# A change to a kernel

A Trainium2 kernel in Tile for eight cores. Each change is traced through the code before it is run; then its result is given, and at the end why.

## The inputs

From the reference program:

~~~python
kernel_name = 'mk_seq_preln_d1_jaxref_r8_ee266e'
~~~

The reference program's inputs, by name, type and shape, before any split over the cores:

~~~text
L0_attn_x: bfloat16 [16, 256, 256]
L0_attn_w_q_down: bfloat16 [192, 256]
L0_attn_q_norm_w: bfloat16 [192]
L0_attn_w_q_nope: bfloat16 [2048, 192]
L0_attn_w_q_rope: bfloat16 [1024, 192]
L0_attn_w_kv_down: bfloat16 [64, 256]
L0_attn_kv_norm_w: bfloat16 [64]
L0_attn_w_k_nope: bfloat16 [2048, 64]
L0_attn_w_v_up: bfloat16 [2048, 64]
L0_attn_w_k_rope: bfloat16 [64, 256]
L0_attn_w_o: bfloat16 [256, 2048]
L0_ffn_up_kernel: bfloat16 [256, 1024]
L0_ffn_up_bias: bfloat16 [1024]
L0_ffn_down_kernel: bfloat16 [1024, 256]
L0_ffn_down_bias: bfloat16 [256]
~~~

## The kernel

This version passes the check below. Lines that stand in the diff are not repeated here, as marked.

~~~python
import numpy as np
import ml_dtypes
import concourse.bass as bass
import concourse.tile as tile
from concourse import mybir
from concourse.kernels.custom_comms.mesh import tile_mesh_allgather_device
ALL = ("core_a", "core_b", "hbm")
GROUPS = [list(range(8))]
F32 = mybir.dt.float32
BF = mybir.dt.bfloat16
I32 = mybir.dt.int32
U16 = mybir.dt.uint16
AF = mybir.ActivationFunctionType
OP = mybir.AluOpType
AX = mybir.AxisListType
SHIFT = 55.0
SCALE = 192.0 ** -0.5
def input_shard_spec():
    return {
        "L0_attn_x": (ALL, None, None),
        "L0_attn_w_v_up": (ALL, None),
        "L0_attn_w_o": (None, ALL),
        "L0_ffn_up_kernel": (None, ALL),
        "L0_ffn_down_kernel": (ALL, None),
    }
def _tables():
    inv = 1.0 / 10000.0 ** (np.arange(0, 64, 2, dtype=np.float32) / 64.0)
    fr = np.arange(256, dtype=np.float32)[:, None] * inv[None, :]
    cos, sin = np.cos(fr), np.sin(fr)
# ... lines 30 to 44 stand in the diff
        tc.psum_pool(name="ps_s", bufs=2) as ps_s,
        tc.psum_pool(name="ps_o", bufs=2) as ps_o,
        tc.psum_pool(name="ps_m", bufs=2) as ps_m,
# ... lines 48 to 214 stand in the diff
        scl = C([128, 16], F32, "scl")
# ... lines 216 to 242 stand in the diff
            wt_[:].rearrange("p a b -> p (a b)").bitcast(U16),
            0x8000,
            g4[:].rearrange("p a b -> p (a b)").bitcast(U16),
# ... lines 246 to 352 stand in the diff
                pu = psm([128, 2, 256], F32, "pu")
                for i in range(2):
# ... lines 355 to 367 stand in the diff
            eng = nc.sync if r % 2 else nc.scalar
            eng.dma_start(
                out=out[2 * r:2 * r + 2, :, :].rearrange("b (s p) h -> p (b s) h", p=128),
                in_=yall[:, r, :].rearrange("p (t h) -> p t h", t=4),
            )
~~~

## The check

Each version is built for the chip and then run in the instruction-level simulator with its race detector on. The run must end, and the outputs must be finite and agree with the reference within bounds. A version can fail by a data race, a semaphore race, a deadlock, NaN or inf, wrong values, a read of memory that it has not written, or a refusal by the build. The simulator fills memory that was never written with NaN and refuses most reads of bytes that still belong to an earlier tile. Tile gives a tile its slot at its first write; tiles of one tag take their slots in the order in which the code first writes them, while other ready work may be reordered; a deadlock over slots is found when the kernel is built.

## Change 1, to the kernel above

~~~diff
--- before.py
+++ after.py
@@ -30,15 +30,16 @@
     q = np.stack([np.tile(cos.T, (4, 1)), np.tile(sin.T, (4, 1))], axis=1)
     k = np.stack([cos.reshape(2, 128, 32), sin.reshape(2, 128, 32)], axis=0)
     k = k.transpose(2, 1, 0, 3)
-    return q.astype(ml_dtypes.bfloat16), np.ascontiguousarray(k).astype(np.float32)
+    k = np.ascontiguousarray(k).astype(np.float32).reshape(128, 128)
+    first = np.concatenate([np.eye(128).astype(ml_dtypes.bfloat16).view(np.float32), k], axis=1)
+    return np.ascontiguousarray(first), q.astype(ml_dtypes.bfloat16)
 def kernel(tc, ins, outs):
     nc = tc.nc
     out = outs[0]
     x = ins["L0_attn_x"]
-    qtab_np, ktab_np = _tables()
+    cst_np, qtab_np = _tables()
+    cst_d = nc.inline_tensor(cst_np, name="cst")
     qtab_d = nc.inline_tensor(qtab_np, name="qtab")
-    ktab_d = nc.inline_tensor(ktab_np, name="ktab")
-    ident_d = nc.inline_tensor(np.eye(128).astype(ml_dtypes.bfloat16), name="ident")
     with (
         tc.sbuf_pool(name="const", bufs=1) as cp,
         tc.sbuf_pool(name="work", bufs=2) as wk,
@@ -48,167 +49,228 @@
     ):
         def C(shape, dt, name):
             return cp.tile(shape, dt, name=name)
-        ident = C([128, 128], BF, "ident")
+        def psm(shape, dt, name):
+            return ps_m.tile(shape, dt, name=name, tag="m")
+        cst = C([128, 192], F32, "cst")
+        ident = cst[:, 0:64].bitcast(BF)
+        ktab = cst[:, 64:192].rearrange("p (t c d) -> p t c d", t=2, c=2)
         x_sb = C([128, 4, 256], BF, "x_sb")
-        nat0 = C([128, 256], BF, "nat0")
-        nat1 = C([64, 256], BF, "nat1")
-        nat2 = C([128, 256], BF, "nat2")
-        wq = C([128, 16, 192], BF, "wq")
-        wk_ = C([128, 16, 64], BF, "wk_")
+        natq = C([96, 2, 256], BF, "natq")
+        natk = C([128, 256], BF, "natk")
+        wq = C([128, 8, 2, 192], BF, "wq")
+        wk_ = C([128, 8, 2, 64], BF, "wk_")
         wr = C([128, 8, 192], BF, "wr")
         qtab = C([128, 2, 256], BF, "qtab_sb")
-        ktab = C([128, 2, 2, 32], F32, "ktab_sb")
-        vecs = C([12, 128], BF, "vecs")
+        nw = C([128, 256], BF, "nw")
+        upb = C([8, 128], BF, "upb")
         upw = C([128, 2, 128], BF, "upw")
         dnw = C([128, 256], BF, "dnw")
         wv = C([128, 2, 64], BF, "wv")
         wo = C([128, 2, 256], BF, "wo")
         dbias = C([128, 256], BF, "dbias")
+        def row(name, n):
+            return ins[name][:].rearrange("(a b) -> a b", a=1).broadcast_to([128, n])
         xr = x[:, :, :].rearrange("b (s p) h -> p (b s) h", p=128)
         nc.sync.dma_start(out=x_sb[:, 0:2, :], in_=xr[:, 0:2, :])
-        nc.scalar.dma_start(out=ident[:], in_=ident_d[:, :])
-        nc.sync.dma_start(out=nat0[:], in_=ins["L0_attn_w_q_down"][0:128, :])
-        nc.scalar.dma_start(out=nat1[:], in_=ins["L0_attn_w_q_down"][128:192, :])
-        nc.sync.dma_start(out=nat2[0:64, :], in_=ins["L0_attn_w_kv_down"][:, :])
-        nc.scalar.dma_start(out=nat2[64:128, :], in_=ins["L0_attn_w_k_rope"][:, :])
+        nc.scalar.dma_start(out=cst[:], in_=cst_d[:, :])
+        nc.sync.dma_start(out=natq[:], in_=ins["L0_attn_w_q_down"][:, :].rearrange("(a p) h -> p a h", p=96))
+        nc.sync.dma_start(out=natk[0:64, :], in_=ins["L0_attn_w_kv_down"][:, :])
+        nc.sync.dma_start(out=natk[64:128, :], in_=ins["L0_attn_w_k_rope"][:, :])
         nc.sync.dma_start(out=x_sb[:, 2:4, :], in_=xr[:, 2:4, :])
-        nc.gpsimd.dma_start(out=wq[:], in_=ins["L0_attn_w_q_nope"][:, :].rearrange("(h d) q -> d h q", d=128))
-        nc.scalar.dma_start(out=wk_[:], in_=ins["L0_attn_w_k_nope"][:, :].rearrange("(h d) q -> d h q", d=128))
-        nc.sync.dma_start(out=wr[:], in_=ins["L0_attn_w_q_rope"][:, :].rearrange("(j r) q -> r j q", r=128))
-        nc.scalar.dma_start(out=ktab[:], in_=ktab_d[:, :, :, :])
-        nc.scalar.dma_start(out=qtab[:], in_=qtab_d[:, :, :])
-        nc.gpsimd.memset(vecs[:], 0.0)
-        qn, kvn = ins["L0_attn_q_norm_w"], ins["L0_attn_kv_norm_w"]
-        nc.sync.dma_start(out=vecs[0:8, :], in_=ins["L0_ffn_up_bias"][:].rearrange("(a b) -> a b", a=8))
-        nc.sync.dma_start(out=vecs[8:9, :], in_=qn[0:128].rearrange("(a b) -> a b", a=1))
-        nc.sync.dma_start(out=vecs[9:10, 0:64], in_=qn[128:192].rearrange("(a b) -> a b", a=1))
-        nc.sync.dma_start(out=vecs[10:11, 0:64], in_=kvn[:].rearrange("(a b) -> a b", a=1))
-        nc.sync.dma_start(out=vecs[10:11, 64:128], in_=kvn[:].rearrange("(a b) -> a b", a=1))
-        nc.gpsimd.dma_start(out=upw[:], in_=ins["L0_ffn_up_kernel"][:, :].rearrange("(k p) f -> p k f", p=128))
-        nc.gpsimd.dma_start(out=dnw[:], in_=ins["L0_ffn_down_kernel"][:, :])
-        nc.gpsimd.dma_start(out=wv[:], in_=ins["L0_attn_w_v_up"][:, :].rearrange("(h v) l -> v h l", v=128))
-        nc.gpsimd.dma_start(out=wo[:], in_=ins["L0_attn_w_o"][:, :].rearrange("(k p) v -> p k v", p=128))
-        nc.gpsimd.dma_start(
-            out=dbias[:],
-            in_=ins["L0_ffn_down_bias"][:].rearrange("(a b) -> a b", a=1).broadcast_to([128, 256]),
-        )
+        nc.sync.dma_start(out=wr[:], in_=ins["L0_attn_w_q_rope"][:, :].rearrange("(r j) q -> r j q", j=8))
+        nc.sync.dma_start(out=nw[:, 0:192], in_=row("L0_attn_q_norm_w", 192))
+        nc.sync.dma_start(out=nw[:, 192:256], in_=row("L0_attn_kv_norm_w", 64))
+        nc.sync.dma_start(out=wq[:], in_=ins["L0_attn_w_q_nope"][:, :].rearrange("(h p e) q -> p h e q", p=128, e=2))
+        nc.sync.dma_start(out=wk_[:], in_=ins["L0_attn_w_k_nope"][:, :].rearrange("(h p e) q -> p h e q", p=128, e=2))
+        nc.sync.dma_start(out=qtab[:], in_=qtab_d[:, :, :])
+        nc.sync.dma_start(out=upw[:], in_=ins["L0_ffn_up_kernel"][:, :].rearrange("(k p) f -> p k f", p=128))
+        nc.sync.dma_start(out=dnw[:], in_=ins["L0_ffn_down_kernel"][:, :])
+        nc.sync.dma_start(out=wo[:], in_=ins["L0_attn_w_o"][:, :].rearrange("(k p) v -> p k v", p=128))
+        nc.sync.dma_start(out=wv[:], in_=ins["L0_attn_w_v_up"][:, :].rearrange("(h v) l -> v h l", v=128))
+        nc.sync.dma_start(out=upb[:], in_=ins["L0_ffn_up_bias"][:].rearrange("(a b) -> a b", a=8))
+        nc.sync.dma_start(out=dbias[:], in_=row("L0_ffn_down_bias", 256))
         nshift = C([128, 1], F32, "nshift")
         nc.vector.memset(nshift[:], -SHIFT)
-        eps5 = C([128, 1], F32, "eps5")
-        nc.vector.memset(eps5[:], 1e-5)
-        eps6 = C([128, 1], F32, "eps6")
-        nc.vector.memset(eps6[:], 1e-6)
         nhalf = C([128, 4], F32, "nhalf")
-        nc.vector.memset(nhalf[:], -0.5)
-        def psm(shape, dt, name):
-            return ps_m.tile(shape, dt, name=name, tag="m")
-        vps = psm([128, 12], BF, "vps")
-        nc.tensor.transpose(vps[:], vecs[:], ident[0:12, 0:12])
-        vcol = C([128, 12], F32, "vcol")
-        nc.vector.tensor_copy(vcol[:], vps[:])
-        kscale = C([128, 1], F32, "kscale")
-        nc.vector.memset(kscale[:], 1.0)
-        nc.vector.tensor_copy(kscale[64:128, :], vcol[64:128, 10:11])
-        wT = C([128, 2, 320], BF, "wT")
-        for kk in range(2):
-            p = psm([128, 320], BF, "wTp")
-            cs = slice(kk * 128, kk * 128 + 128)
-            nc.tensor.transpose(p[:, 0:128], nat0[:, cs], ident[:])
-            nc.tensor.transpose(p[:, 128:192], nat1[:, cs], ident[0:64, 0:64])
-            nc.tensor.transpose(p[:, 192:320], nat2[:, cs], ident[:])
-            nc.scalar.copy(wT[:, kk, :], p[:])
-        def ln_rows(src, dst_bf, eps_t, idx, use_pool):
-            st = wk.tile([128, 6], F32, name="st")
-            mv = wk.tile([128, 2], F32, name="mv")
-            rs = wk.tile([128, 1], F32, name="rs")
-            nc.vector.bn_stats(st[:], src)
-            nc.vector.bn_aggr(mv[:], st[:])
-            if use_pool:
-                t = wk.tile([128, 1], F32, name="lt")
-                nc.vector.tensor_scalar(t[:], mv[:, 1:2], 1e-5, None, op0=OP.add)
-                nc.gpsimd.tensor_tensor(rs[:], t[:], nhalf[:, 0:1], op=OP.pow)
-            else:
-                t = wk.tile([128, 1], F32, name="lt")
-                nc.scalar.activation(t[:], mv[:, 1:2], AF.Ln, bias=eps_t[:], scale=1.0)
-                nc.scalar.activation(rs[:], t[:], AF.Exp, scale=-0.5)
-            nc.vector.tensor_scalar(dst_bf, src, mv[:, 0:1], rs[:], op0=OP.subtract, op1=OP.mult)
+        nc.gpsimd.memset(nhalf[:], -0.5)
+        kt_tok = C([128, 4, 129], BF, "kt_tok")
+        nc.gpsimd.memset(kt_tok[:, :, 128:129], 1.0)
+        def rsqrt_cols(dst, src, n, eps):
+            nc.gpsimd.tensor_scalar(dst, src, eps, None, op0=OP.add)
+            nc.gpsimd.tensor_tensor(dst, dst, nhalf[:, 0:n], op=OP.pow)
+        st = C([128, 4, 6], F32, "st")
+        mv = C([128, 4, 2], F32, "mv")
+        rs1 = C([128, 4], F32, "rs1")
+        xn = C([128, 4, 256], BF, "xn")
         xnT = C([128, 2, 512], BF, "xnT")
         cqT0 = C([128, 512], BF, "cqT0")
         cqT1 = C([64, 512], BF, "cqT1")
         Kp = C([128, 512], BF, "Kp")
-        kt_tok = C([128, 4, 129], BF, "kt_tok")
-        nc.vector.memset(kt_tok[:, :, 128:129], 1.0)
-        for t in range(4):
-            ts = slice(t * 128, t * 128 + 128)
-            xn = wk.tile([128, 256], BF, name="xn")
-            ln_rows(x_sb[:, t, :], xn[:], eps5, t, False)
-            p = psm([128, 2, 128], BF, "xnTp")
-            for kk in range(2):
-                nc.tensor.transpose(p[:, kk, :], xn[:, kk * 128:kk * 128 + 128], ident[:])
-            nc.vector.tensor_copy(xnT[:, :, ts], p[:])
-            pr = psm([128, 320], F32, "pr")
-            for kk in range(2):
-                nc.tensor.matmul(pr[:], lhsT=xnT[:, kk, ts], rhs=wT[:, kk, :], start=(kk == 0), stop=(kk == 1))
-            ss = wk.tile([128, 2], F32, name="ss")
-            sl = wk.tile([128, 2], F32, name="sl")
-            rr = wk.tile([128, 2], F32, name="rr")
-            junk = wk.tile([128, 192], BF, name="junk")
-            nc.scalar.activation(junk[:], pr[:, 0:192], AF.Square, scale=192.0 ** -0.5, accum_out=ss[:, 0:1])
-            nc.scalar.activation(junk[:, 0:64], pr[:, 192:256], AF.Square, scale=0.125, accum_out=ss[:, 1:2])
-            nc.scalar.activation(sl[:], ss[:], AF.Ln, bias=eps6[:], scale=1.0)
-            nc.scalar.activation(rr[:], sl[:], AF.Exp, scale=-0.5)
-            cq = wk.tile([128, 192], BF, name="cq")
-            nc.vector.tensor_scalar(cq[:], pr[:, 0:192], rr[:, 0:1], None, op0=OP.mult)
-            nc.vector.tensor_scalar(kt_tok[:, t, 64:128], pr[:, 192:256], rr[:, 1:2], None, op0=OP.mult)
-            m1 = wk.tile([128, 2, 32], F32, name="m1")
-            m2 = wk.tile([128, 2, 32], F32, name="m2")
-            prk = pr[:, 256:320].rearrange("p (a d) -> p a d", a=2)
-            cosb = ktab[:, t % 2, 0:1, :].broadcast_to([128, 2, 32])
-            sinb = ktab[:, t % 2, 1:2, :].broadcast_to([128, 2, 32])
-            nc.vector.tensor_tensor(m1[:], prk, cosb, op=OP.mult)
-            nc.vector.tensor_tensor(m2[:], prk, sinb, op=OP.mult)
-            nc.vector.tensor_tensor(kt_tok[:, t, 0:32], m1[:, 0, :], m2[:, 1, :], op=OP.subtract)
-            nc.vector.tensor_tensor(kt_tok[:, t, 32:64], m1[:, 1, :], m2[:, 0, :], op=OP.add)
-            p2 = psm([128, 3, 128], BF, "p2")
-            nc.tensor.transpose(p2[:, 0, :], cq[:, 0:128], ident[:])
-            nc.tensor.transpose(p2[0:64, 1, :], cq[:, 128:192], ident[:])
-            nc.tensor.transpose(p2[:, 2, :], kt_tok[:, t, 0:128], ident[:])
-            nc.vector.tensor_copy(cqT0[:, ts], p2[:, 0, :])
-            nc.vector.tensor_copy(cqT1[:, ts], p2[0:64, 1, :])
-            nc.vector.tensor_scalar(Kp[:, ts], p2[:, 2, :], kscale[:], None, op0=OP.mult)
+        ss = C([128, 4, 2], F32, "ss")
+        rr = C([128, 4, 2], F32, "rr")
+        wT = C([128, 2, 320], BF, "wT")
+        junk = C([128, 192], BF, "junk")
+        def ln1(b):
+            for t in (2 * b, 2 * b + 1):
+                nc.vector.bn_stats(st[:, t, :], x_sb[:, t, :])
+                nc.vector.bn_aggr(mv[:, t, :], st[:, t, :])
+            rsqrt_cols(rs1[:, 2 * b:2 * b + 2], mv[:, 2 * b:2 * b + 2, 1], 2, 1e-5)
+            for t in (2 * b, 2 * b + 1):
+                nc.vector.tensor_scalar(xn[:, t, :], x_sb[:, t, :], mv[:, t, 0:1], rs1[:, t:t + 1], op0=OP.subtract, op1=OP.mult)
+        ln1(0)
+        for kk in range(2):
+            p = psm([128, 320], BF, "wTp")
+            cs = slice(kk * 128, kk * 128 + 128)
+            for a in range(2):
+                nc.tensor.transpose(p[:, a * 96:a * 96 + 96], natq[:, a, cs], ident[0:96, 0:96])
+            nc.tensor.transpose(p[:, 192:320], natk[:, cs], ident)
+            nc.scalar.copy(wT[:, kk, :], p[:])
+        ln1(1)
+        R0 = C([128, 2, 16, 4, 8], BF, "R0")
+        R1 = C([64, 2, 16, 4, 8], BF, "R1")
+        def rope_weights():
+            pb = ps_s.tile([128, 2, 8, 128], BF, name="pb", tag="s")
+            for j in range(8):
+                nc.tensor.transpose(pb[:, 0, j, :], wr[:, j, 0:128], ident)
+            for j in range(8):
+                nc.tensor.transpose(pb[0:64, 1, j, :], wr[:, j, 128:192], ident)
+            s0 = pb[:, 0, :, :].rearrange("p j (h a d) -> p a h d j", h=16, a=2)
+            s1 = pb[0:64, 1, :, :].rearrange("p j (h a d) -> p a h d j", h=16, a=2)
+            nc.scalar.copy(R0[:, 0], s0[:, 0])
+            nc.scalar.copy(R0[:, 1], s0[:, 1])
+            nc.scalar.copy(R1[:, 0], s1[:, 0])
+            nc.vector.tensor_copy(R1[:, 1], s1[:, 1])
+        def proj(b):
+            bs = slice(b * 256, b * 256 + 256)
+            T = (2 * b, 2 * b + 1)
+            p = psm([128, 2, 256], BF, "xnTp")
+            for i, t in enumerate(T):
+                for kk in range(2):
+                    nc.tensor.transpose(p[:, kk, i * 128:i * 128 + 128], xn[:, t, kk * 128:kk * 128 + 128], ident)
+            nc.scalar.copy(xnT[:, :, bs], p[:])
+            pr = ps_s.tile([128, 2, 512], F32, name="pr", tag="s")
+            for i, t in enumerate(T):
+                for kk in range(2):
+                    nc.tensor.matmul(pr[:, i, 0:320], lhsT=xnT[:, kk, t * 128:t * 128 + 128], rhs=wT[:, kk, :], start=(kk == 0), stop=(kk == 1))
+            for i, t in enumerate(T):
+                nc.scalar.activation(junk[:, 0:192], pr[:, i, 0:192], AF.Square, scale=192.0 ** -0.5, accum_out=ss[:, t, 0:1])
+                nc.scalar.activation(junk[:, 0:64], pr[:, i, 192:256], AF.Square, scale=0.125, accum_out=ss[:, t, 1:2])
+            s2 = ss[:, 2 * b:2 * b + 2, :].rearrange("p t c -> p (t c)")
+            r2 = rr[:, 2 * b:2 * b + 2, :].rearrange("p t c -> p (t c)")
+            rsqrt_cols(r2, s2, 4, 1e-6)
+            m1 = wk.tile([128, 2, 2, 32], F32, name="m1")
+            m2 = wk.tile([128, 2, 2, 32], F32, name="m2")
+            for i in range(2):
+                prk = pr[:, i, 256:320].rearrange("p (a d) -> p a d", a=2)
+                cosb = ktab[:, i, 0:1, :].broadcast_to([128, 2, 32])
+                sinb = ktab[:, i, 1:2, :].broadcast_to([128, 2, 32])
+                nc.vector.tensor_tensor(m1[:, i], prk, cosb, op=OP.mult)
+                nc.vector.tensor_tensor(m2[:, i], prk, sinb, op=OP.mult)
+            kk_ = kt_tok[:, 2 * b:2 * b + 2, :]
+            nc.gpsimd.tensor_tensor(kk_[:, :, 0:32], m1[:, :, 0, :], m2[:, :, 1, :], op=OP.subtract)
+            nc.gpsimd.tensor_tensor(kk_[:, :, 32:64], m1[:, :, 1, :], m2[:, :, 0, :], op=OP.add)
+            p2 = psm([128, 3, 256], BF, "p2")
+            for i, t in enumerate(T):
+                cq = wk.tile([128, 192], BF, name="cq")
+                nc.vector.scalar_tensor_tensor(cq[:], pr[:, i, 0:192], rr[:, t, 0:1], nw[:, 0:192], op0=OP.mult, op1=OP.mult)
+                nc.vector.scalar_tensor_tensor(kt_tok[:, t, 64:128], pr[:, i, 192:256], rr[:, t, 1:2], nw[:, 192:256], op0=OP.mult, op1=OP.mult)
+                ts = slice(i * 128, i * 128 + 128)
+                nc.tensor.transpose(p2[:, 0, ts], cq[:, 0:128], ident)
+                nc.tensor.transpose(p2[0:64, 1, ts], cq[:, 128:192], ident)
+                nc.tensor.transpose(p2[:, 2, ts], kt_tok[:, t, 0:128], ident)
+            nc.vector.tensor_copy(cqT0[:, bs], p2[:, 0, :])
+            nc.scalar.copy(cqT1[:, bs], p2[0:64, 1, :])
+            nc.scalar.copy(Kp[:, bs], p2[:, 2, :])
         M0 = C([128, 1024], BF, "M0")
         M1 = C([64, 1024], BF, "M1")
-        for hh in range(2):
+        def absorbed_weights(hh):
             pa = ps_s.tile([128, 2, 512], F32, name="pa", tag="s")
             for h in range(8):
                 H = hh * 8 + h
-                nc.tensor.matmul(pa[:, 0, h * 64:h * 64 + 64], lhsT=wq[:, H, 0:128], rhs=wk_[:, H, :], start=True, stop=True)
-                nc.tensor.matmul(pa[0:64, 1, h * 64:h * 64 + 64], lhsT=wq[:, H, 128:192], rhs=wk_[:, H, :], start=True, stop=True)
-            nc.scalar.activation(M0[:, hh * 512:hh * 512 + 512], pa[:, 0, :], AF.Copy, scale=vcol[:, 8:9])
-            nc.scalar.activation(M1[:, hh * 512:hh * 512 + 512], pa[0:64, 1, :], AF.Copy, scale=vcol[0:64, 9:10])
-        R0 = C([128, 2, 16, 32], BF, "R0")
-        R1 = C([64, 2, 16, 32], BF, "R1")
-        for jj in range(2):
-            pb = ps_s.tile([128, 2, 4, 128], BF, name="pb", tag="s")
-            for j in range(4):
-                J = jj * 4 + j
-                nc.tensor.transpose(pb[:, 0, j, :], wr[:, J, 0:128], ident[:])
-                nc.tensor.transpose(pb[0:64, 1, j, :], wr[:, J, 128:192], ident[:])
-            s0 = pb[:, 0, :, :].rearrange("p j (h a d) -> p (j h) a d", h=2, a=2)
-            s1 = pb[0:64, 1, :, :].rearrange("p j (h a d) -> p (j h) a d", h=2, a=2)
+                ps = slice(64 * (H % 2), 64 * (H % 2) + 64)
+                for e in range(2):
+                    nc.tensor.matmul(pa[:, 0, h * 64:h * 64 + 64], lhsT=wq[ps, H // 2, e, 0:128], rhs=wk_[ps, H // 2, e, :], start=(e == 0), stop=(e == 1))
+                for e in range(2):
+                    nc.tensor.matmul(pa[0:64, 1, h * 64:h * 64 + 64], lhsT=wq[ps, H // 2, e, 128:192], rhs=wk_[ps, H // 2, e, :], start=(e == 0), stop=(e == 1))
+            nc.scalar.copy(M0[:, hh * 512:hh * 512 + 512], pa[:, 0, :])
+            nc.vector.tensor_copy(M1[:, hh * 512:hh * 512 + 512], pa[0:64, 1, :])
+        Qps, abs_, t1s, t3s = [], [], [], []
+        for b in range(2):
+            Qps.append(C([128, 16, 256], BF, f"Qp{b}"))
+            abs_.append(C([128, 2, 4, 256], BF, f"ab{b}"))
+            t1s.append(C([128, 4, 256], BF, f"t1{b}"))
+            t3s.append(C([128, 4, 256], BF, f"t3{b}"))
+        def rope_mm(b, g):
+            bs = slice(b * 256, b * 256 + 256)
+            pr2 = psm([128, 2, 256], F32, "pr2")
             for a in range(2):
-                nc.vector.tensor_scalar(R0[:, a, jj * 8:jj * 8 + 8, :], s0[:, :, a, :], vcol[:, 8:9], None, op0=OP.mult)
-                nc.vector.tensor_scalar(R1[:, a, jj * 8:jj * 8 + 8, :], s1[:, :, a, :], vcol[0:64, 9:10], None, op0=OP.mult)
+                l0 = R0[:, a, 4 * g:4 * g + 4].rearrange("p h d j -> p (h d j)")
+                l1 = R1[:, a, 4 * g:4 * g + 4].rearrange("p h d j -> p (h d j)")
+                nc.tensor.matmul(pr2[:, a, :], lhsT=l0, rhs=cqT0[:, bs], start=True, stop=False)
+                nc.tensor.matmul(pr2[:, a, :], lhsT=l1, rhs=cqT1[:, bs], start=False, stop=True)
+            nc.scalar.copy(abs_[b][:, :, g, :], pr2[:])
+        def rope_rot(b, g2):
+            gs = slice(2 * g2, 2 * g2 + 2)
+            A, B = abs_[b][:, 0, gs, :], abs_[b][:, 1, gs, :]
+            t1, t3 = t1s[b], t3s[b]
+            cosb = qtab[:, 0:1, :].broadcast_to([128, 2, 256])
+            sinb = qtab[:, 1:2, :].broadcast_to([128, 2, 256])
+            t2 = wk.tile([128, 2, 256], BF, name="t2")
+            t4 = wk.tile([128, 2, 256], BF, name="t4")
+            nc.vector.tensor_tensor(t1[:, gs], A, cosb, op=OP.mult)
+            nc.vector.tensor_tensor(t2[:], B, sinb, op=OP.mult)
+            nc.vector.tensor_tensor(t1[:, gs], t1[:, gs], t2[:], op=OP.subtract)
+            nc.vector.tensor_tensor(t3[:, gs], B, cosb, op=OP.mult)
+            nc.vector.tensor_tensor(t4[:], A, sinb, op=OP.mult)
+            nc.vector.tensor_tensor(t3[:, gs], t3[:, gs], t4[:], op=OP.add)
+            Qv = Qps[b][:].rearrange("p (g h) q -> p g h q", h=4)
+            for h4 in range(4):
+                ps = slice(32 * h4, 32 * h4 + 32)
+                nc.sync.dma_start(out=Qv[0:32, gs, h4, :], in_=t1[ps, gs, :])
+                nc.sync.dma_start(out=Qv[32:64, gs, h4, :], in_=t3[ps, gs, :])
+        def latent(b, jj):
+            bs = slice(b * 256, b * 256 + 256)
+            Q2 = Qps[b][:].rearrange("p (j e) q -> p j e q", e=2)
+            pl = psm([128, 2, 256], F32, "pl")
+            for j in range(2):
+                J = jj * 2 + j
+                nc.tensor.matmul(pl[:, j, :], lhsT=M0[:, J * 128:J * 128 + 128], rhs=cqT0[:, bs], start=True, stop=False)
+                nc.tensor.matmul(pl[:, j, :], lhsT=M1[:, J * 128:J * 128 + 128], rhs=cqT1[:, bs], start=False, stop=True)
+            nc.scalar.copy(Q2[64:128, 2 * jj:2 * jj + 2, 0, :], pl[0:64, :, :])
+            nc.vector.tensor_copy(Q2[64:128, 2 * jj:2 * jj + 2, 1, :], pl[64:128, :, :])
+        proj(0)
+        rope_weights()
+        for g in range(2):
+            rope_mm(0, g)
+        rope_rot(0, 0)
+        for g in range(2, 4):
+            rope_mm(0, g)
+        rope_rot(0, 1)
+        for hh in range(2):
+            absorbed_weights(hh)
+        for jj in range(4):
+            latent(0, jj)
+        proj(1)
+        vps = psm([128, 8], BF, "vps")
+        nc.tensor.transpose(vps[:], upb[:], ident[0:8, 0:8])
+        vcol = C([128, 8], F32, "vcol")
+        nc.vector.tensor_copy(vcol[:], vps[:])
         pack = C([128, 768], BF, "pack")
         pall = C([128, 8, 768], BF, "pall")
         pq = psm([128, 4, 128], BF, "pq")
         for kk in range(2):
-            nc.tensor.transpose(pq[:, kk, :], upw[:, kk, :], ident[:])
-            nc.tensor.transpose(pq[:, 2 + kk, :], dnw[:, kk * 128:kk * 128 + 128], ident[:])
+            nc.tensor.transpose(pq[:, kk, :], upw[:, kk, :], ident)
+            nc.tensor.transpose(pq[:, 2 + kk, :], dnw[:, kk * 128:kk * 128 + 128], ident)
         wt_ = C([128, 16, 32], BF, "wt_")
-        nc.vector.tensor_copy(wt_[:].rearrange("p a b -> p (a b)"), pq[:].rearrange("p a b -> p (a b)"))
+        nc.scalar.copy(wt_[:].rearrange("p a b -> p (a b)"), pq[:].rearrange("p a b -> p (a b)"))
+        qa = C([128, 16, 32], BF, "qa")
+        wa = C([128, 16, 32], BF, "wa")
+        nc.vector.tensor_scalar(
+            wa[:].rearrange("p a b -> p (a b)").bitcast(U16), wt_[:].rearrange("p a b -> p (a b)").bitcast(U16),
+            0x7FFF, None, op0=OP.bitwise_and,
+        )
         amax = C([128, 16], F32, "amax")
-        nc.vector.tensor_reduce(amax[:], wt_[:], axis=AX.X, op=OP.max, apply_absolute_value=True)
+        nc.vector.tensor_reduce(amax[:], wa[:], axis=AX.X, op=OP.max)
         nc.vector.tensor_scalar(amax[:], amax[:], 1e-30, None, op0=OP.max)
         p2e = C([128, 16], F32, "p2e")
         nc.vector.tensor_scalar(p2e[:].bitcast(I32), amax[:].bitcast(I32), 0x7F800000, None, op0=OP.bitwise_and)
@@ -216,27 +278,19 @@
         nc.vector.tensor_scalar(scl[:], p2e[:], 0.25, None, op0=OP.mult)
         isc = C([128, 16], F32, "isc")
         nc.vector.reciprocal(isc[:], scl[:])
-        qa = C([128, 16, 32], BF, "qa")
-        wa = C([128, 16, 32], BF, "wa")
-        nc.vector.tensor_scalar(
-            wa[:].rearrange("p a b -> p (a b)").bitcast(U16), wt_[:].rearrange("p a b -> p (a b)").bitcast(U16),
-            0x7FFF, None, op0=OP.bitwise_and,
-        )
-        nc.vector.tensor_tensor(qa[:], wa[:], isc[:].unsqueeze(2).broadcast_to([128, 16, 32]), op=OP.mult)
+        QE = nc.gpsimd
+        QE.tensor_tensor(qa[:], wa[:], isc[:].unsqueeze(2).broadcast_to([128, 16, 32]), op=OP.mult)
         qf = qa[:].rearrange("p a b -> p (a b)")
         g1 = C([128, 512], BF, "g1")
-        g2 = C([128, 512], BF, "g2")
+        g2_ = C([128, 512], BF, "g2")
         g3 = C([128, 512], BF, "g3")
-        nc.vector.tensor_scalar(g1[:], qf, 0.25, None, op0=OP.is_ge)
-        for m in (0.75, 1.25, 1.75):
-            nc.vector.scalar_tensor_tensor(g1[:], qf, m, g1[:], op0=OP.is_ge, op1=OP.add)
-        nc.vector.tensor_scalar(g2[:], qf, 2.5, None, op0=OP.is_ge)
-        nc.vector.scalar_tensor_tensor(g2[:], qf, 3.5, g2[:], op0=OP.is_ge, op1=OP.add)
-        nc.vector.tensor_scalar(g3[:], qf, 5.0, 2.0, op0=OP.is_ge, op1=OP.mult)
-        nc.vector.tensor_tensor(g2[:], g2[:], g3[:], op=OP.add)
-        nc.vector.scalar_tensor_tensor(g1[:], g1[:], 0.5, g2[:], op0=OP.mult, op1=OP.add)
+        nc.vector.tensor_scalar(g1[:], qf, 0.25, 0.5, op0=OP.is_ge, op1=OP.mult)
+        for m, s in ((0.75, 0.5), (1.25, 0.5), (1.75, 0.5), (2.5, 1.0), (3.5, 1.0), (5.0, 2.0)):
+            gg = wk.tile([128, 512], BF, name="gg")
+            nc.vector.tensor_scalar(gg[:], qf, m, s, op0=OP.is_ge, op1=OP.mult)
+            QE.tensor_tensor(g1[:], g1[:], gg[:], op=OP.add)
         g4 = C([128, 16, 32], BF, "g4")
-        nc.vector.tensor_tensor(g4[:], g1[:].rearrange("p (a b) -> p a b", a=16), scl[:].unsqueeze(2).broadcast_to([128, 16, 32]), op=OP.mult)
+        QE.tensor_tensor(g4[:], g1[:].rearrange("p (a b) -> p a b", a=16), scl[:].unsqueeze(2).broadcast_to([128, 16, 32]), op=OP.mult)
         g5 = C([128, 4, 128], BF, "g5")
         nc.vector.scalar_tensor_tensor(
             g5[:].rearrange("p a b -> p (a b)").bitcast(U16),
@@ -246,107 +300,80 @@
             op0=OP.bitwise_and,
             op1=OP.bitwise_or,
         )
-        pz = psm([128, 4, 128], BF, "pz")
-        for kk in range(4):
-            nc.tensor.transpose(pz[:, kk, :], g5[:, kk, :], ident[:])
-        nc.vector.tensor_copy(pack[:, 0:512], pz[:].rearrange("p a b -> p (a b)"))
         pw = psm([128, 2, 256], BF, "pw")
         for h in range(2):
             for kk in range(2):
-                nc.tensor.transpose(pw[:, h, kk * 128:kk * 128 + 128], wo[:, kk, h * 128:h * 128 + 128], ident[:])
+                nc.tensor.transpose(pw[:, h, kk * 128:kk * 128 + 128], wo[:, kk, h * 128:h * 128 + 128], ident)
         woT = C([128, 2, 256], BF, "woT")
         nc.vector.tensor_copy(woT[:], pw[:])
         pn = psm([128, 256], F32, "pn")
         nc.tensor.matmul(pn[0:64, :], lhsT=wv[:, 0, :], rhs=woT[:, 0, :], start=True, stop=True)
         nc.tensor.matmul(pn[64:128, :], lhsT=wv[:, 1, :], rhs=woT[:, 1, :], start=True, stop=True)
-        nc.vector.tensor_scalar(pack[:, 512:768], pn[:], vcol[:, 10:11], None, op0=OP.mult)
+        nc.vector.tensor_copy(pack[:, 512:768], pn[:])
+        pz = psm([128, 4, 128], BF, "pz")
+        for kk in range(4):
+            nc.tensor.transpose(pz[:, kk, :], g5[:, kk, :], ident)
+        nc.vector.tensor_copy(pack[:, 0:512], pz[:].rearrange("p a b -> p (a b)"))
         tile_mesh_allgather_device(tc, pall[:], pack[:], "R p f -> S p R f", replica_groups=GROUPS)
         rl = C([128, 2, 4, 2, 4], F32, "rl")
         x2 = C([128, 4, 256], F32, "x2")
+        xn2 = C([128, 4, 256], BF, "xn2")
         xn2T = C([128, 2, 512], BF, "xn2T")
         y = C([128, 4, 256], BF, "y")
-        for b in range(2):
-            bs = slice(b * 256, b * 256 + 256)
-            Qp = wk.tile([128, 16, 256], BF, name="Qp")
-            ab = wk.tile([128, 2, 4, 256], BF, name="ab")
-            for g in range(4):
-                pr2 = psm([128, 2, 256], F32, "pr2")
-                for a in range(2):
-                    l0 = R0[:, a, 4 * g:4 * g + 4, :].rearrange("p h d -> p (h d)")
-                    l1 = R1[:, a, 4 * g:4 * g + 4, :].rearrange("p h d -> p (h d)")
-                    nc.tensor.matmul(pr2[:, a, :], lhsT=l0, rhs=cqT0[:, bs], start=True, stop=False)
-                    nc.tensor.matmul(pr2[:, a, :], lhsT=l1, rhs=cqT1[:, bs], start=False, stop=True)
-                nc.scalar.copy(ab[:, :, g, :], pr2[:])
-            cosb = qtab[:, 0:1, :].broadcast_to([128, 4, 256])
-            sinb = qtab[:, 1:2, :].broadcast_to([128, 4, 256])
-            t1 = wk.tile([128, 4, 256], BF, name="t1")
-            t2 = wk.tile([128, 4, 256], BF, name="t2")
-            t3 = wk.tile([128, 4, 256], BF, name="t3")
-            t4 = wk.tile([128, 4, 256], BF, name="t4")
-            nc.vector.tensor_tensor(t1[:], ab[:, 0, :, :], cosb, op=OP.mult)
-            nc.vector.tensor_tensor(t2[:], ab[:, 1, :, :], sinb, op=OP.mult)
-            nc.vector.tensor_tensor(t1[:], t1[:], t2[:], op=OP.subtract)
-            nc.vector.tensor_tensor(t3[:], ab[:, 1, :, :], cosb, op=OP.mult)
-            nc.vector.tensor_tensor(t4[:], ab[:, 0, :, :], sinb, op=OP.mult)
-            nc.vector.tensor_tensor(t3[:], t3[:], t4[:], op=OP.add)
-            Qv = Qp[:].rearrange("p (g h) q -> p g h q", h=4)
-            for h4 in range(4):
-                ps = slice(32 * h4, 32 * h4 + 32)
-                nc.sync.dma_start(out=Qv[0:32, :, h4, :], in_=t1[ps, :, :])
-                nc.sync.dma_start(out=Qv[32:64, :, h4, :], in_=t3[ps, :, :])
-            Q2 = Qp[:].rearrange("p (j e) q -> p j e q", e=2)
-            for jj in range(4):
-                pl = psm([128, 2, 256], F32, "pl")
-                for j in range(2):
-                    J = jj * 2 + j
-                    nc.tensor.matmul(pl[:, j, :], lhsT=M0[:, J * 128:J * 128 + 128], rhs=cqT0[:, bs], start=True, stop=False)
-                    nc.tensor.matmul(pl[:, j, :], lhsT=M1[:, J * 128:J * 128 + 128], rhs=cqT1[:, bs], start=False, stop=True)
-                nc.scalar.copy(Q2[64:128, 2 * jj:2 * jj + 2, 0, :], pl[0:64, :, :])
-                nc.vector.tensor_copy(Q2[64:128, 2 * jj:2 * jj + 2, 1, :], pl[64:128, :, :])
-            OT = wk.tile([128, 8, 256], BF, name="OT")
-            for g in range(4):
-                P = wk.tile([128, 2, 4, 256], BF, name="P", bufs=3)
-                for kt in range(2):
-                    sc = ps_s.tile([128, 4, 256], F32, name="sc", tag="s")
-                    for i in range(2):
+        last_exp = [None]
+        def attend(b, g, OT):
+            Qp = Qps[b]
+            P = wk.tile([128, 2, 4, 256], BF, name="P", bufs=3)
+            for kt in range(2):
+                sc = ps_s.tile([128, 4, 256], F32, name="sc", tag="s")
+                for i in range(2):
+                    nc.tensor.matmul(
+                        sc[:, 2 * i:2 * i + 2, :].rearrange("p a q -> p (a q)"),
+                        lhsT=Kp[:, b * 256 + kt * 128:b * 256 + kt * 128 + 128],
+                        rhs=Qp[:, 4 * g + 2 * i:4 * g + 2 * i + 2, :].rearrange("p a q -> p (a q)"),
+                        start=True, stop=True,
+                    )
+                last_exp[0] = nc.scalar.activation(P[:, kt, :, :], sc[:], AF.Exp, bias=nshift[:], scale=SCALE)
+            On = wk.tile([128, 2, 4, 64], BF, name="On")
+            for qt in range(2):
+                o = ps_o.tile([128, 4, 65], F32, name="o", tag="o")
+                for h in range(4):
+                    for kt in range(2):
                         nc.tensor.matmul(
-                            sc[:, 2 * i:2 * i + 2, :].rearrange("p a q -> p (a q)"),
-                            lhsT=Kp[:, b * 256 + kt * 128:b * 256 + kt * 128 + 128],
-                            rhs=Qp[:, 4 * g + 2 * i:4 * g + 2 * i + 2, :].rearrange("p a q -> p (a q)"),
-                            start=True, stop=True,
+                            o[:, h, :], lhsT=P[:, kt, h, qt * 128:qt * 128 + 128],
+                            rhs=kt_tok[:, 2 * b + kt, 64:129], start=(kt == 0), stop=(kt == 1),
                         )
-                    nc.scalar.activation(P[:, kt, :, :], sc[:], AF.Exp, bias=nshift[:], scale=SCALE)
-                On = wk.tile([128, 2, 4, 64], BF, name="On")
+                r = rl[:, b, g, qt, :]
+                nc.vector.reciprocal(r, o[:, :, 64])
+                nc.vector.tensor_tensor(On[:, qt, :, :], o[:, :, 0:64], r.unsqueeze(2).broadcast_to([128, 4, 64]), op=OP.mult)
+            pt = psm([128, 2, 2, 128], BF, "pt")
+            for j in range(2):
                 for qt in range(2):
-                    o = ps_o.tile([128, 4, 65], F32, name="o")
-                    for h in range(4):
-                        for kt in range(2):
-                            nc.tensor.matmul(
-                                o[:, h, :], lhsT=P[:, kt, h, qt * 128:qt * 128 + 128],
-                                rhs=kt_tok[:, 2 * b + kt, 64:129], start=(kt == 0), stop=(kt == 1),
-                            )
-                    r = rl[:, b, g, qt, :]
-                    nc.vector.reciprocal(r, o[:, :, 64])
-                    nc.vector.tensor_tensor(On[:, qt, :, :], o[:, :, 0:64], r.unsqueeze(2).broadcast_to([128, 4, 64]), op=OP.mult)
-                pt = psm([128, 2, 2, 128], BF, "pt")
-                for j in range(2):
-                    for qt in range(2):
-                        nc.tensor.transpose(pt[:, j, qt, :], On[:, qt, 2 * j:2 * j + 2, :].rearrange("p h l -> p (h l)"), ident[:])
-                nc.vector.tensor_copy(OT[:, 2 * g:2 * g + 2, :], pt[:].rearrange("p j a q -> p j (a q)"))
+                    nc.tensor.transpose(pt[:, j, qt, :], On[:, qt, 2 * j:2 * j + 2, :].rearrange("p h l -> p (h l)"), ident)
+            nc.vector.tensor_copy(OT[:, 2 * g:2 * g + 2, :], pt[:].rearrange("p j a q -> p j (a q)"))
+        st2 = C([128, 4, 6], F32, "st2")
+        mv2 = C([128, 4, 2], F32, "mv2")
+        rs2 = C([128, 4], F32, "rs2")
+        def oproj(b, OT):
+            T = (2 * b, 2 * b + 1)
+            po = psm([128, 2, 256], F32, "po")
             for qt in range(2):
-                t = 2 * b + qt
-                po = psm([128, 256], F32, "po")
                 for j in range(8):
-                    nc.tensor.matmul(po[:], lhsT=OT[:, j, qt * 128:qt * 128 + 128], rhs=pall[:, j, 512:768], start=(j == 0), stop=(j == 7))
-                nc.vector.tensor_tensor(x2[:, t, :], po[:], x_sb[:, t, :], op=OP.add)
-                xn = wk.tile([128, 256], BF, name="xn2")
-                ln_rows(x2[:, t, :], xn[:], eps5, t, True)
-                p = psm([128, 2, 128], BF, "xnTp2")
+                    nc.tensor.matmul(po[:, qt, :], lhsT=OT[:, j, qt * 128:qt * 128 + 128], rhs=pall[:, j, 512:768], start=(j == 0), stop=(j == 7))
+            for qt, t in enumerate(T):
+                nc.vector.tensor_tensor(x2[:, t, :], po[:, qt, :], x_sb[:, t, :], op=OP.add)
+                nc.vector.bn_stats(st2[:, t, :], x2[:, t, :])
+                nc.vector.bn_aggr(mv2[:, t, :], st2[:, t, :])
+            rsqrt_cols(rs2[:, 2 * b:2 * b + 2], mv2[:, 2 * b:2 * b + 2, 1], 2, 1e-5)
+            p = psm([128, 2, 256], BF, "xnTp2")
+            for qt, t in enumerate(T):
+                nc.vector.tensor_scalar(xn2[:, t, :], x2[:, t, :], mv2[:, t, 0:1], rs2[:, t:t + 1], op0=OP.subtract, op1=OP.mult)
                 for kk in range(2):
-                    nc.tensor.transpose(p[:, kk, :], xn[:, kk * 128:kk * 128 + 128], ident[:])
-                nc.vector.tensor_copy(xn2T[:, :, t * 128:t * 128 + 128], p[:])
+                    nc.tensor.transpose(p[:, kk, qt * 128:qt * 128 + 128], xn2[:, t, kk * 128:kk * 128 + 128], ident)
+            nc.vector.tensor_copy(xn2T[:, :, b * 256:b * 256 + 256], p[:])
+            for t in T:
                 nc.gpsimd.tensor_tensor(x2[:, t, :], x2[:, t, :], dbias[:], op=OP.add)
-        for b in range(2):
+        def ffn(b):
             bs = slice(b * 256, b * 256 + 256)
             hT = wk.tile([128, 8, 256], BF, name="hT")
             for f2 in range(4):
@@ -355,13 +382,31 @@
                     f = 2 * f2 + i
                     for kk in range(2):
                         nc.tensor.matmul(pu[:, i, :], lhsT=pall[:, f, kk * 128:kk * 128 + 128], rhs=xn2T[:, kk, bs], start=(kk == 0), stop=(kk == 1))
-                    nc.scalar.activation(hT[:, f, :], pu[:, i, :], AF.Gelu_apprx_tanh, bias=vcol[:, f:f + 1], scale=1.0)
+                with tc.issue_after(last_exp[0].ins):
+                    for i in range(2):
+                        f = 2 * f2 + i
+                        nc.scalar.activation(hT[:, f, :], pu[:, i, :], AF.Gelu_apprx_tanh, bias=vcol[:, f:f + 1], scale=1.0)
             for qt in range(2):
                 t = 2 * b + qt
                 pd = ps_o.tile([128, 256], F32, name="pd", tag="o")
                 for f in range(8):
                     nc.tensor.matmul(pd[:], lhsT=hT[:, f, qt * 128:qt * 128 + 128], rhs=pall[:, f, 256:512], start=(f == 0), stop=(f == 7))
                 nc.vector.tensor_tensor(y[:, t, :], pd[:], x2[:, t, :], op=OP.add)
+        OT0 = C([128, 8, 256], BF, "OT0")
+        OT1 = C([128, 8, 256], BF, "OT1")
+        for g in range(4):
+            attend(0, g, OT0)
+            rope_mm(1, g)
+            if g % 2:
+                rope_rot(1, g // 2)
+            latent(1, g)
+        for g in range(4):
+            attend(1, g, OT1)
+            if g == 1:
+                oproj(0, OT0)
+        ffn(0)
+        oproj(1, OT1)
+        ffn(1)
         yall = C([128, 8, 1024], BF, "yall")
         tile_mesh_allgather_device(tc, yall[:], y[:].rearrange("p t h -> p (t h)"), "R p f -> S p R f", replica_groups=GROUPS)
         for r in range(8):
~~~

### Trace

1. The diff, in its order.
- Tables: identity and `ktab` are packed into `cst` [128,192] F32; `qtab` stays.
- Loads: `natq` [96,2,256], `natk`, `wq` [128,8,2,192], `wk_` [128,8,2,64], `wr` with a new row split, `nw`, `upb`, mostly on `nc.sync`.
- `rsqrt_cols` on GpSimd replaces Ln/Exp; `ln1`, `proj`, `rope_weights`, `absorbed_weights`, `rope_mm`, `rope_rot` and `latent` become functions; PSUM tags are "s", "m" and "o".
- Quantisation: adds move to `QE = nc.gpsimd`, `gg` rotates in `wk`, and `g2_`, `g3` lose their use.
- `pz` is filled after `pn`; `pn` is copied unscaled.
- Attention, output projection and FFN are split and interleaved; `issue_after` orders Gelu behind the last Exp.

2. Constants. `np.eye(128)` in bf16 viewed as float32 has 64 columns, and `k.reshape(128, 128)` adds 128, so 192. `cst[:, 0:64].bitcast(BF)` is [128,128]. After the transpose `k` is (p,t,c,d), matching "p (t c d) -> p t c d"; `ktab[:, i]` with i = t mod 2 is the old row. `cst[:]` is written whole by one DMA. Closed.

3. Down weights. `natq` row a*96+p transposes to columns a*96 to a*96+95: a=0 gives 0 to 95, a=1 gives 96 to 191. `natk` fills 192 to 319. All 320 columns of `wTp` are written, 640 bytes, one bank.

4. Rope weights. Row r*8+j of `w_q_rope` sits at `wr[r, j]`. With r = (h a d), d=4, the row is h*64 + a*32 + d*8 + j. `s0` is p a h d j, and `R0[:, a]` is h d j, so the flattened index is h*32 + d*8 + j. First row 0 and last row 15*64+32+24+7 = 1023 agree. `pb` is 2*8*128*2 = 4096 bytes, each first index one bank. Partitions 64 to 127 of the second bank are unwritten, but only `pb[0:64, 1]` is read.

5. Norm weights. The old code scaled M0, M1, R0, R1 by the q norm, latent K rows through `kscale`, and V through `pn`. Now `cq` is multiplied by `nw[:, 0:192]` and the latent part of `kt_tok` by `nw[:, 192:256]`; K and V both come from that tile, and `pn` is copied plainly. Each weight is applied once. The two DMAs write all 256 columns first.

6. GpSimd operands. `rsqrt_cols` reads `mv`, `ss` and `nhalf`, all SBUF. `m1` and `m2` are SBUF; their PSUM source is read by VectorE with one PSUM input. `kt_tok[:, :, 128:129]` is set to 1.0 and read as rhs column 64. No GpSimd operand is PSUM.

7. Quantisation. A value above 5 sums 4*0.5 + 1 + 1 + 2 = 6; between 1.75 and 2.5 it gives 2. These match the old sum. `wa` has its sign cleared before the maximum, replacing the absolute flag. `g2_` and `g3` are neither written nor read, so no stale read follows.

8. PSUM space. Tag "s": `pr`, `pb`, `pa`, `sc` are 4096 bytes, two banks, times 2 = 4. Tag "o": `o` is 1040 bytes and `pd` 1024, times 2 = 2 banks. Tag "m": `po`, `pl`, `pr2` are 2048, `p2` 1536, times 2 = 2. The total is 8.

9. Can slots form a cycle? `pr`(0), `pb`, `pa`, `pa`, `pr`(1), then `sc`: with both slots held, the next waits until the readers of an earlier tile free one, and those need only earlier code. In "m", `xnTp` precedes `p2`, and `pz` waits for `g5`, which needs `pq` only. `gg` has two slots and each is freed by one GpSimd add. Gelu waits for `last_exp[0]`, the Exp of `attend(1, 3)`, written earlier. No cycle is visible.

10. Absorbed weights: is every product right? Row H*128+n lies in block H//2 at p = 64*(H%2) + n//2, e = n%2, so summing e over 64 partitions is the full 128. H=0 uses partitions 0:64, H=1 uses 64:128, H=15 uses 64:128 of block 7. Values agree. Each `start` clears bits only of groups already finished in issue order.

11. Are those matmuls ordered in PSUM? The old code contracted 128 partitions in every one. Now H=0 issues e=0,1 into `pa[:, 0, 0:64]` and e=0,1 into `pa[0:64, 1, 0:64]` from rows 0 to 63. H=1 then writes `pa[:, 0, 64:128]` and `pa[0:64, 1, 64:128]` from rows 64 to 127. `pa[:, 0]` is exactly 2048 bytes, one bank, so both row tiles write one bank in the same quadrants. H=6 and H=7 repeat this.

12. Does anything separate them? Both are TensorE instructions, with no read of `pa` until all eight heads are done, so only queue order stands between them. The Trainium skill (PSUM) states that different row tiles cannot access one bank at the same time, that software must synchronise them, and that such writes raise a collision. Two matmuls into the other bank lie between same-bank writes of the two tiles, which spreads them in time, and the Trainium skill (TensorE) has matmuls start and complete in program order. That lessens the overlap on the clock but is no wait.

13. Remaining places. `cqT1` matmuls use rows 0 to 63 beside rows 0 to 127, which overlap in the array and are not disjoint row tiles. `pn[0:64]` and `pn[64:128]` are column tiles over different quadrants. `rope_rot` writes partitions 0 to 63 of `Qps` by DMA and `latent` partitions 64 to 127, together covering all 16 heads before `attend`.

14. Forecast. Data paths, slots and values close. The one open place is `absorbed_weights`, where row tiles 0:64 and 64:128 write one bank of `pa` with queue order alone; a PSUM bank conflict is the likeliest first failure, softened by the two intervening matmuls.

Verdict before the run: it fails with a data race (chance of passing: 46 in 100).

### Result

The version failed with a data race.

~~~text
concourse.bass_interp.WorkerRaceCondition: Worker process crashed during simulation: 1 (exit code 1), 2 (exit code 1), 3 (exit code 1), 4 (exit code 1), 5 (exit code 1), 6 (exit code 1), 7 (exit code 1), 8 (exit code 1)
Worker 1 raised bass_rust.PsumBankConflict: PSUM bank conflict (core 0): PE WRITE(pa_316) and the earlier PE WRITE(pa_316) both use PSUM bank 0, partitions 0-31, and nothing orders them: the earlier instruction is PE instruction #76 and engine PE is only synchronized with PE instructions through #28. PSUM collision: two Tensor Engine matmuls from different row tiles (stationary operands at SBUF partitions 0 and 64, tiling mode 64x128) write the same PSUM bank quadrant (partitions 0-127 and 0-127) without ordering. The PE array runs different row tiles of one tiling mode concurrently; on trn2 t [cut]
Prior Instruction I-318 :  PE Matmult out=[dt.float32@pa_316_set:[[1024, 128], [1, 64]]] in=[dt.bfloat16@wk__114_set+64:[[1024, 64], [1, 64]], dt.bfloat16@wq_113_set+192:[[3072, 64], [1, 128]]] start_tensor_calc=False stop_tensor_calc=True tile_size=(64, 128) tile_position=(0, 0) ldweights=False  layer=timed_kernel
Current Instruction I-321 :  PE Matmult out=[dt.float32@pa_316_set+64:[[1024, 128], [1, 64]]] in=[dt.bfloat16@wk__114_set+65536:[[1024, 64], [1, 64]], dt.bfloat16@wq_113_set+196608:[[3072, 64], [1, 128]]] start_tensor_calc=True stop_tensor_calc=False tile_size=(64, 128) tile_position=(64, 0) ldweights=False  layer=timed_kernel
Prior Instruction Traceback:
File "kernel.py", line 250, in kernel
absorbed_weights(hh)
File "kernel.py", line 192, in absorbed_weights
nc.tensor.matmul(pa[:, 0, h * 64:h * 64 + 64], lhsT=wq[ps, H // 2, e, 0:128], rhs=wk_[ps, H // 2, e, :], start=(e == 0), stop=(e == 1))
~~~

## Trying a fix

Step 11 found it: I-318 is H=0, e=1 (position (0, 0), column 0) and I-321 is H=1, e=0 (position (64, 0), column 64), both writing `pa_316`, bank 0. The repair gives each `pa` tile heads of one parity only, keeping the paired-row loads.

~~~diff
--- before.py
+++ after.py
@@ -187,5 +187,5 @@
             pa = ps_s.tile([128, 2, 512], F32, name="pa", tag="s")
             for h in range(8):
-                H = hh * 8 + h
+                H = 2 * h + hh
                 ps = slice(64 * (H % 2), 64 * (H % 2) + 64)
                 for e in range(2):
@@ -193,6 +193,8 @@
                 for e in range(2):
                     nc.tensor.matmul(pa[0:64, 1, h * 64:h * 64 + 64], lhsT=wq[ps, H // 2, e, 128:192], rhs=wk_[ps, H // 2, e, :], start=(e == 0), stop=(e == 1))
-            nc.scalar.copy(M0[:, hh * 512:hh * 512 + 512], pa[:, 0, :])
-            nc.vector.tensor_copy(M1[:, hh * 512:hh * 512 + 512], pa[0:64, 1, :])
+            M0v = M0[:].rearrange("p (j e n) -> p j e n", e=2, n=64)
+            M1v = M1[:].rearrange("p (j e n) -> p j e n", e=2, n=64)
+            nc.scalar.copy(M0v[:, :, hh, :], pa[:, 0, :].rearrange("p (j n) -> p j n", n=64))
+            nc.vector.tensor_copy(M1v[:, :, hh, :], pa[0:64, 1, :].rearrange("p (j n) -> p j n", n=64))
         Qps, abs_, t1s, t3s = [], [], [], []
         for b in range(2):
~~~

Each `pa` now receives one row tile, rows 0 to 63 for `hh` 0 and 64 to 127 for `hh` 1, and the two live tiles share no bank. Head 2*h+hh lands at column h*128+hh*64 of `M0` and `M1`, its old place, and both calls fill all 1024 columns. PSUM space is unchanged. The remaining risk is a later fault in the large reordering that the race hid, since steps 12 and 13 name no other row-tile pair. Chance of passing: 84 in 100.

The patched version passed the check.

The run confirms that the race is gone and that the reordered columns of `M0` and `M1` give right values; the patched version was not run on a chip. It cures the fault: no `pa` tile mixes row tiles, no wait is added between the matmuls, and the paired-row loads stay. It gives up an early start: `latent(0, 0)` and `latent(0, 1)`, which needed only the first `absorbed_weights` call, now need both. The printed code shows no other place to mend.

## Why change 1 failed

The rule is in the message and in the Trainium skill (PSUM): different row tiles may not use one bank at the same time, and software must order them. Queue order does not count as that ordering for the checker.

The earlier kernel was protected by `wq[:, H, 0:128]`: all 128 partitions, so one row tile.

Whether a chip is exposed too is not shown: that page reports error 1004 for such writes at four or more fp32 columns, and here there are 64. This exact sequence, with two matmuls between, was not run on one.

The trace in hindsight. The forecast was right, and step 11 decided it: it set rows 0 to 63 and 64 to 127 against one bank and named the pair of heads. Step 12 found that only queue order stood between them.

In step 12 the remark that two matmuls in between lessen "the overlap on the clock" is a guess that no run shows; the result settles that the checker gives it no weight. The simulation stopped at this conflict, so the values of steps 2 to 7 and 10 were not tested to the end on the failing version. The build went through, which bears out the slots of steps 8 and 9, and the patched version, which differs in `absorbed_weights` alone, passed the whole check. The second bank of `pa` had the same pattern, which the message does not name; the patch mends it as well, since both banks of a tile now take heads of one parity.

To carry over. When a change makes matmuls contract over disjoint partition ranges that are different row tiles, such as 0:64 and 64:128 here, check that two of them in one tiling mode never write the same PSUM bank and quadrant without a wait or an explicit drain between them: TensorE queue order is not enough across row tiles of one tiling mode.
